# A change to a kernel

A Trainium2 kernel in raw Bass. Each change is traced through the code before it is run; then its result is given, and at the end why.

## The inputs

From the reference program:

~~~python
kernel_name = 'mk_adaln_d1_jaxref_r8_28a4c7'
_drawn_inputs = setup_inputs
def setup_inputs(seed: int=0):
    np.random.seed(seed)
    _w = jnp.asarray
    def _L0_attn_setup():
        import jax, jax.numpy as jnp
        import numpy as np
        EMBED_DIM = 256
        NUM_HEADS = 16
        HEAD_DIM = EMBED_DIM // NUM_HEADS
        KV_C = 64
        Q_C = 192
        B, S = (2, 256)
        SCALE = 1.0 / np.sqrt(HEAD_DIM)
        key = jax.random.key(seed)
        ks = jax.random.split(key, 6)
        init = lambda k, shape: jax.random.normal(k, shape, dtype=jnp.float32) / np.sqrt(shape[1])
        return {'x': jax.random.normal(ks[0], (B, S, EMBED_DIM), dtype=jnp.float32), 'w_dq': init(ks[1], (Q_C, EMBED_DIM)), 'w_uq': init(ks[2], (NUM_HEADS * HEAD_DIM, Q_C)), 'w_dkv': init(ks[3], (KV_C, EMBED_DIM)), 'w_ukv': init(ks[4], (2 * NUM_HEADS * HEAD_DIM, KV_C)), 'w_out': init(ks[5], (EMBED_DIM, EMBED_DIM))}
    _L0_attn_in = _L0_attn_setup()
    def _L0_ffn_setup():
        import jax, jax.numpy as jnp
        import numpy as np
        H = 256
        key = jax.random.key(seed)
        ks = jax.random.split(key, 10)
        s = 1.0 / np.sqrt(H)
        x = jax.random.normal(ks[0], (4, 256, H), dtype=jnp.float32)
        Wg = jax.random.uniform(ks[1], (2, H), jnp.float32, -s, s)
        W0a = jax.random.uniform(ks[2], (2 * H, H), jnp.float32, -s, s)
        b0a = jax.random.uniform(ks[3], (2 * H,), jnp.float32, -s, s)
        W0b = jax.random.uniform(ks[4], (H, 2 * H), jnp.float32, -s, s)
        b0b = jax.random.uniform(ks[5], (H,), jnp.float32, -s, s)
        W1a = jax.random.uniform(ks[6], (2 * H, H), jnp.float32, -s, s)
        b1a = jax.random.uniform(ks[7], (2 * H,), jnp.float32, -s, s)
        W1b = jax.random.uniform(ks[8], (H, 2 * H), jnp.float32, -s, s)
        b1b = jax.random.uniform(ks[9], (H,), jnp.float32, -s, s)
        return {'x': x, 'Wg': Wg, 'W0a': W0a, 'b0a': b0a, 'W0b': W0b, 'b0b': b0b, 'W1a': W1a, 'b1a': b1a, 'W1b': W1b, 'b1b': b1b}
    _L0_ffn_in = _L0_ffn_setup()
    _L0_c = _w((lambda *s: np.random.randn(*s).astype(np.float32) * 0.05)(16, 256))
    _L0_wmod = _w((lambda *s: np.random.randn(*s).astype(np.float32) * 0.05)(256, 6 * 256) * 256 ** (-0.5))
    _d = {'L0_attn_x': _L0_attn_in['x'], 'L0_attn_w_dq': _L0_attn_in['w_dq'], 'L0_attn_w_uq': _L0_attn_in['w_uq'], 'L0_attn_w_dkv': _L0_attn_in['w_dkv'], 'L0_attn_w_ukv': _L0_attn_in['w_ukv'], 'L0_attn_w_out': _L0_attn_in['w_out'], 'L0_ffn_Wg': _L0_ffn_in['Wg'], 'L0_ffn_W0a': _L0_ffn_in['W0a'], 'L0_ffn_b0a': _L0_ffn_in['b0a'], 'L0_ffn_W0b': _L0_ffn_in['W0b'], 'L0_ffn_b0b': _L0_ffn_in['b0b'], 'L0_ffn_W1a': _L0_ffn_in['W1a'], 'L0_ffn_b1a': _L0_ffn_in['b1a'], 'L0_ffn_W1b': _L0_ffn_in['W1b'], 'L0_ffn_b1b': _L0_ffn_in['b1b'], 'L0_c': _L0_c, 'L0_wmod': _L0_wmod}
    _x0 = _d['L0_attn_x']
    _d['L0_attn_x'] = jax.random.normal(jax.random.fold_in(jax.random.key(seed), 1), (16, 256, 256), dtype=_x0.dtype)
    del _x0
    return _d
def setup_inputs(seed=0):
    import zlib
    import numpy as np
    out = dict(_drawn_inputs(seed))
    spreads = {}
    factors = {'L0_ffn_b0a': 8.0, 'L0_ffn_b0b': 8.0, 'L0_ffn_b1a': 8.0, 'L0_ffn_b1b': 8.0}
    for name, (base, spread) in spreads.items():
        noise = np.random.default_rng([zlib.crc32(name.encode()), seed]).standard_normal(out[name].shape)
        drawn = base * np.exp(spread * noise) if base else spread * noise
        out[name] = jnp.asarray(drawn.astype(out[name].dtype))
    for name, factor in factors.items():
        out[name] = (out[name] * factor).astype(out[name].dtype)
    return out
~~~

## The kernel

This version passes the check below. Parts that the changes do not touch are left out, as marked.

~~~python
from contextlib import ExitStack
import concourse.bass as bass
from concourse import mybir
ALU = mybir.AluOpType
ACT = mybir.ActivationFunctionType
AX_X = mybir.AxisListType.X
F32 = mybir.dt.float32
F32R = mybir.dt.float32r
BF16 = mybir.dt.bfloat16
I32 = mybir.dt.int32
P = 128
EPS = 1e-5
# ... lines 13 to 19 left out
class Batch:
    def __init__(self, n, batches):
        self.n, self.pair, self.third = n, n % 2, n % 3
        self.turn = n // 2
        self.off = not 0 <= n < batches
# ... lines 25 to 27 left out
def block_kernel(nc, x, w_dq, w_uqT, w_dkvT, w_ukT, w_uvT, w_outT, wgT, waT, wbT, ba, bb, cT, wmod, out):
    NB, S, D = x.shape
# ... lines 30 to 34 left out
    TT = S // P
# ... lines 36 to 41 left out
    R = NSPLIT * HD
    RM = R + 3
    assert S == 2 * P and D == 2 * P and C == 64 and NH == 16 and F == 4 * D and NB % 2 == 0 and NB >= 8
    CH = 6
    LOADS = 16 * NSPLIT
    TOKENS = NB * S
    TS = 4 * P
    TJ = TS // P
    NT = TOKENS // TS + 1
    SLOTS = NT * TS
    ROW = 3 * D + 1
# ... lines 53 to 59 left out
    with ctx:
        ps_s = ctx.enter_context(nc.psum_tensor("ps_s", [P, 1024], F32))
        ps_t = ctx.enter_context(nc.psum_tensor("ps_t", [P, 1024], F32))
        ps_o = psum("ps_o")
        ps_a, ps_b, ps_c = psum("ps_a"), psum("ps_b"), psum("ps_c")
# ... lines 65 to 75 left out
        modT = sb("modT", [P, NB, 4])
        choice_w = sb("choice_w", [P, D])
        margin = sb("margin", [P, TT])
        firsts = sb("firsts", [P, NB * TT], BF16)
        count = sb("count", [P, NB * TT + 1], BF16)
        from_end = sb("from_end", [P, NB * TT])
# ... lines 82 to 84 left out
        slot = sb("slot", [P, NT * TJ])
        gap = sb("gap", [P, NT * TJ])
        in_gap = sb("in_gap", [P, NT * TJ])
        tile_start, tile_bit, tile_second = sb("tile_start", [P, NT]), sb("tile_bit", [P, NT]), sb("tile_second", [P, NT])
        n_first = sb("n_first", [P, 1])
# ... lines 90 to 96 stand in the diff
            return attention.enter_context(nc.sbuf_tensor(name, shape, dt))
        XR = 8
        qs, ks = ([early(f"{side}{i}", [RM, NH, S], BF16) for i in range(3)] for side in ("qs", "ks"))
        xs = early("xs", [P, XR * TT, D])
        wq = [early(f"wq{i}", [P, KT, D], F32R) for i in range(2)]
# ... lines 102 to 106 left out
        h32 = early("h32", [P, KT, S])
        h_hi, h_lo = early("h_hi", [P, KT, S], F32R), early("h_lo", [P, KT, S], F32R)
        parts_q, parts_k = early("parts_q", [P, 3, KT * S], BF16), early("parts_k", [P, 3, KT * S], BF16)
        rest_q, rest_k = early("rest_q", [P, KT * S]), early("rest_k", [P, KT * S])
        ckv = early("ckv", [P, S], F32R)
# ... lines 112 to 115 left out
        mx_rows = early("mx_rows", [3 * NH, S], BF16)
        p_all = early("p_all", [P, NH * (S + P)])
        p0 = p_all[:, 0:NH * S].rearrange("p (h s) -> p h s", h=NH)
        p1 = p_all[:, NH * S:].rearrange("p (h s) -> p h s", h=NH)
        oT = early("oT", [P, 4, S])
        rden = early("rden", [P, TT, NH])
        attn = early("attn", [P, TT, D])
        a_hi, a_lo = early("a_hi", [P, KT, S], F32R), early("a_lo", [P, KT, S], F32R)
# ... lines 124 to 126 left out
        comb = [early(f"comb{i}", [P, TT, ROW]) for i in range(2)]
# ... lines 128 to 131 left out
        rows_dram = nc.dram_tensor("mod_rows_scratch", (NB, 4 * D), F32, kind="Internal").ap()
        sorted_dram = nc.dram_tensor("sorted_scratch", (SLOTS, ROW), F32, kind="Internal").ap()
        raw = p_all[:]
        cuts = [KT * 6 * D, KT * D, KT * 2 * C, D]
        at = [sum(cuts[:i]) for i in range(5)]
# ... lines 137 to 141 left out
        flat = [c[:].rearrange("p t w -> p (t w)") for c in comb]
# ... lines 143 to 147 left out
        mod_rows = flat[1][0:NB, 0:4 * D].rearrange("p (r d) -> p r d", d=D)
        sign = flat[1][0:NB, 4 * D:6 * D].rearrange("p (r d) -> p r d", d=D)
# ... lines 150 to 153 left out
        hid_hi, hid_lo = sb("hid_hi", [P, FE, TS], F32R), sb("hid_lo", [P, FE, TS], F32R)
        hid = sb("hid", [P, FE, TS])
        g_hi, g_lo = sb("g_hi", [P, KT, TS], F32R), sb("g_lo", [P, KT, TS], F32R)
        tile_rows = [sb(f"tile_rows{i}", [P, TJ, ROW]) for i in range(TILES)]
# ... lines 158 to 163 left out
        rows_in0, rows_in1, last_in0, last_in1, q_in0, q_in1, k_in0, k_in1, maxrows_in = (sem(n) for n in
            "rows_in0 rows_in1 last_in0 last_in1 q_in0 q_in1 k_in0 k_in1 maxrows_in".split())
# ... lines 166 to 173 left out
        ot_done, rden_ready, attn_ready, at_done, a_hi_ready, a_lo_ready, op_done, gated_ready, x1_ready = (sem(n) for n in
            "ot_done rden_ready attn_ready at_done a_hi_ready a_lo_ready op_done gated_ready x1_ready".split())
        scaled_ready, g_ready, margin_ready, firsts_ready, count_ready, offset_ready, rank_done, pos_ready = (sem(n) for n in
            "scaled_ready g_ready margin_ready firsts_ready count_ready offset_ready rank_done pos_ready".split())
        number_ready, sorted0, sorted1, so_far_ready, fill_ready, filled = (sem(n) for n in
            "number_ready sorted0 sorted1 so_far_ready fill_ready filled".split())
# ... lines 180 to 190 left out
        q_in, k_in = (q_in0, q_in1), (k_in0, k_in1)
        splits = [(wdkv[0][:], wdkv[1][:], wdkv_raw), (wuk[0][:], wuk[1][:], wuk_raw), (wuv[0][:], wuv[1][:], wuv_raw),
                  (wq[0][:], wq[1][:], ps_a[:].rearrange("p (k f) -> p k f", k=KT)), (wout[0][:], wout[1][:], wout_raw),
                  (wa[0][:], wa[1][:], wa_raw), (wb[0][:, 0:FE, :], wb[1][:, 0:FE, :], wb_raw[0]),
                  (wb[0][:, FE:FT, :], wb[1][:, FE:FT, :], wb_raw[1])]
# ... lines 196 to 204 stand in the diff
            for s in range(NB + LAGS):
                step(lambda lag: Batch(s - lag, NB))
        def slots_of(b):
            return slice(TT * (b.n % XR), TT * (b.n % XR) + TT)
        block = ctx.enter_context(nc.Block())
        @block.sync
        def _(sp):
            x_rows = x.rearrange("b (t p) d -> p (b t) d", p=P)
            def load_x(b):
                if b.off:
                    return
                wait(sp, x1_ready, b.n - XR + 1)
                wait(sp, x_in[b.pair], 16 * b.turn)
                sp.dma_start(xs[:, slots_of(b), :], x_rows[:, TT * b.n:TT * b.n + TT, :]).then_inc(x_in[b.pair], 16)
# ... lines 219 to 221 left out
            def store_mod_rows(b):
# ... lines 223 to 225 left out
                sp.dma_start(rows_dram, flat[1][0:NB, 0:4 * D]).then_inc(mod_rows_stored, 16)
            def load_rows(b):
# ... lines 228 to 234 left out
                sp.dma_start(rows[b.pair][:].rearrange("p r d -> p (r d)"), rows_dram[b.n:b.n + 1, 0:3 * D].to_broadcast([P, 3 * D])
                             ).then_inc(rows_in[b.pair], 16)
            def load_last_gate(b):
                if b.off:
                    return
                if b.first:
                    sp.wait_ge(w_lo, ALL_SPLITS)
                wait(sp, put[b.pair], 32 * b.turn)
                for t in range(TT):
                    sp.dma_start(comb[b.pair][:, t, 2 * D:3 * D], rows_dram[b.n:b.n + 1, 3 * D:4 * D].to_broadcast([P, D])
                                 ).then_inc(last_in[b.pair], 16)
            def load_maxima(b):
                if b.off:
                    return
                sp.wait_ge(mt_ready, b.n + 1)
                sp.dma_start(qs[b.third][R:RM, :, :], mx_rows[:]).then_inc(maxrows_in, 16)
            def stack(b, part, side, parts, stacked, ready, done):
# ... lines 252 to 256 left out
                for n in range(NSPLIT):
                    if SPLITS[n][side] == part:
                        sp.dma_start(stacked[b.third][n * HD:(n + 1) * HD, :, :], parts[:, part, :]).then_inc(done[b.pair], 16)
# ... lines 260 to 263 left out
            load_x(Batch(0, NB))
# ... lines 265 to 274 left out
            load_x(Batch(1, NB))
            sp.dma_start(wmod_raw[:, :, 2 * D:6 * D], wmod_by_row[:, :, 2 * D:6 * D]).then_inc(mod_rest_in, 16)
            load_x(Batch(2, NB))
            def rest_of_weights(b):
# ... lines 279 to 283 left out
                    half = slice(k * F // 2, (k + 1) * F // 2)
                    if k == 1:
                        sp.wait_ge(consts_ready, CONSTS)
                    sp.dma_start(wb_raw[k], wbT[half, :].rearrange("(k p) f -> p k f", p=P)).then_inc(ffn_in, 16)
                sp.dma_start(wg_raw, wgT.rearrange("(o d) e -> o (d e)", o=1).to_broadcast([P, 2 * D])).then_inc(ffn_in, 16)
# ... lines 289 to 297 stand in the diff
                stack_k(at(1), 1)
# ... lines 299 to 305 stand in the diff
                return sorted_dram[i * TS:(i + 1) * TS, :].rearrange("(j p) w -> p j w", p=P)
            def load_g(i):
                if i >= NT:
                    return
                k = i % TILES
                wait(sp, out_stored[k], 16 * TJ * (i // TILES))
                sp.dma_start(tile_rows[k][:, :, 0:D], tile_source(i)[:, :, 0:D]).then_inc(g_in[k], 16)
            def load_rest(i):
                k = i % TILES
                sp.dma_start(tile_rows[k][:, :, D:ROW], tile_source(i)[:, :, D:ROW]).then_inc(rest_in[k], 16)
            for n in range(2):
                sp.wait_ge(put[n], 16 * NB)
# ... lines 318 to 324 left out
        def _(pe):
# ... lines 326 to 329 left out
            READERS = {
                "T1": ((h32_ready, 1, 1),), "Q": ((q1_ready, 1, 1), (qr_ready, 1, 1)), "CKV": ((ckv_ready, 1, 1),),
                "K": ((k1_ready, 1, 1), (kr_ready, 1, 1)), "V": ((v_ready, 1, 1),), "MT": ((mt_ready, 1, 1),),
                "PVa": ((o_ready, 2, 1),), "PVb": ((o_ready, 2, 2),), "OT0": ((attn_ready, 2, 2),), "OT1": ((attn_ready, 2, 1),),
                "AT": ((a_hi_ready, 1, 1), (a_lo_ready, 1, 1)), "OP": ((gated_ready, 1, 1),), "RANK": ((pos_ready, 1, 1),)}
# ... lines 335 to 340 left out
            def modulation():
                for w in range(2):
                    for f in range(KT):
                        block, col = w * KT + f, w * D + f * P
                        for k in range(KT):
                            mm = pe.matmul(ps_t[:, block * NB:(block + 1) * NB], wmod_raw[:, k, col:col + P],
# ... lines 347 to 351 left out
            def s_chunk(b, c):
                if b.off:
                    return
                if c == 0:
                    pe.wait_ge(q_in[b.pair], LOADS * (b.turn + 1))
                    pe.wait_ge(k_in[b.pair], LOADS * (b.turn + 1))
# ... lines 358 to 369 left out
            def st_chunk(b, c):
# ... lines 371 to 379 left out
                width = S - P * tile
                a_bank = 512 // width
                for h in range(n):
                    pe.matmul(ps_t[:, h * width:(h + 1) * width], ks[b.third][0:RM, h0 + h, tile * P:(tile + 1) * P],
                              qs[b.third][0:RM, h0 + h, tile * P:S], start=h % a_bank == 0, stop=False)
# ... lines 385 to 387 left out
            def values(b, g, *users):
                if b.off:
                    return
                if g == 0:
                    pe.wait_ge(v_ready, b.n + 1)
                pe.wait_ge(exp_done, CH * b.n + ST_OF_GROUP[g])
                bank_left(users)
                for n in range(4):
                    h = 4 * g + n
                    dst = BANK[("PVa", "PVb")[g // 2]][32 * n:32 * n + HD + 1, (g % 2) * S:(g % 2 + 1) * S]
                    pe.matmul(dst, v[b.third][:, 0, h, :], p0[:, h, :], start=True, stop=False)
                    mm = pe.matmul(dst[:, P:S], v[b.third][:, 1, h, :], p1[:, h, :], start=False, stop=True)
                mm.then_inc(pv_done, 1)
            def turn_values(b, t, *users):
                if b.off:
                    return
                pe.wait_ge(o_ready, 2 * (b.n + 1))
                bank_left(users)
                for g in range(4):
                    mm = pe.transpose(BANK[f"OT{t}"][:, g * P:(g + 1) * P], oT[:, g, t * P:(t + 1) * P], ident[:])
                mm.then_inc(ot_done, 1)
            def turn(dst, src, done):
                for k in range(KT):
                    for t in range(TT):
                        mm = pe.transpose(dst[:, k * S + t * P:k * S + (t + 1) * P], src[:, t, k * P:(k + 1) * P], ident[:])
                mm.then_inc(done, 1)
            def turn_z1(b, *users):
                if b.off or b.first:
                    return
                pe.wait_ge(z1_ready, b.n + 1)
                bank_left(users)
                turn(BANK["T1"], z1, t1_done)
            def turn_attn(b, *users):
                if b.off:
                    return
                pe.wait_ge(attn_ready, 2 * (b.n + 1))
                bank_left(users)
                turn(BANK["AT"], attn, at_done)
            def turn_maxima(b, *users):
                if b.off:
                    return
                pe.wait_ge(max_split, 4 * (b.n + 1))
                bank_left(users)
                wait_alone(pe)
                for t in range(TT):
                    mm = pe.transpose(mt_out[:, t * P:(t + 1) * P], mx_parts[:, t, :, :].rearrange("p c h -> p (c h)"), ident_b[:])
                mm.then_inc(mt_done, 1)
            def project_q(b, *users):
                if b.off:
                    return
                pe.wait_ge(h_hi_ready, b.n + 1)
                pe.wait_ge(h_lo_ready, b.n + 1)
                bank_left(users)
                for n in range(KT):
                    for k in range(KT):
                        cols = slice(n * P, (n + 1) * P)
                        mm = product(BANK["Q"][:, n * S:(n + 1) * S], (wq[0][:, k, cols], wq[1][:, k, cols]),
                                     (h_hi[:, k, :], h_lo[:, k, :]), k == 0, k == KT - 1)
                mm.then_inc(q_done, 1)
            def compress(b, *users):
                if b.off:
                    return
                pe.wait_ge(h_hi_ready, b.n + 1)
                pe.wait_ge(h_lo_ready, b.n + 1)
                bank_left(users)
                for k in range(KT):
                    mm = product(BANK["CKV"][:, 0:S], (wdkv[0][:, k, :], wdkv[1][:, k, :]), (h_hi[:, k, :], h_lo[:, k, :]),
                                 k == 0, k == KT - 1)
                mm.then_inc(ckv_done, 1)
            def expand_k(b, *users):
                if b.off:
                    return
                pe.wait_ge(ckv_ready, b.n + 1)
                bank_left(users)
                for n in range(KT):
                    for w in range(2):
                        mm = pe.matmul(BANK["K"][:, n * S:(n + 1) * S], wuk[w][:, n * P:(n + 1) * P], ckv[:], start=w == 0, stop=w == 1)
                mm.then_inc(k_done, 1)
            def expand_v(b, *users):
# ... lines 467 to 470 left out
                for t in range(TT):
                    for w in range(2):
                        mm = pe.matmul(BANK["V"][:, t * D:(t + 1) * D], ckv[:, t * P:(t + 1) * P], wuv[w][:], start=w == 0, stop=w == 1)
                mm.then_inc(v_done, 1)
            def project_out(b, *users):
# ... lines 476 to 482 left out
                for t in range(TT):
                    tok = slice(t * P, (t + 1) * P)
                    for k in range(KT):
                        mm = product(BANK["OP"][:, t * D:(t + 1) * D], (a_hi[:, k, tok], a_lo[:, k, tok]),
                                     (wout[0][:, k, :], wout[1][:, k, :]), k == 0, k == KT - 1)
                mm.then_inc(op_done, 1)
            def rank(b, *users):
                if b.off:
                    return
                pe.wait_ge(firsts_ready, b.n + 1)
                pe.wait_ge(count_ready, 2 * (b.n + 1))
                bank_left(users)
                pe.matmul(BANK["RANK"][:, 0:TT], below_b[:], firsts[:, TT * b.n:TT * b.n + TT], start=True, stop=False)
                pe.matmul(BANK["RANK"][:, 0:TT], ones_b[:], count[:, TT * b.n:TT * b.n + TT], start=False, stop=False)
                pe.matmul(BANK["RANK"][:, TT:TT + 1], ones_b[:], count[:, TT * (b.n + 1):TT * (b.n + 1) + 1], start=False, stop=True
                          ).then_inc(rank_done, 1)
# ... lines 499 to 502 left out
            for n in range(KT):
                for k in range(2):
                    mm = pe.matmul(ps_a[:, n * D:(n + 1) * D], wdq_raw[0:QROWS, k, n * P:(n + 1) * P], wuq_raw[0:QROWS, k, :],
# ... lines 506 to 510 left out
            turn(BANK["T1"], z1, t1_done)
            pe.wait_ge(mod_rest_in, 16)
            for n, block in enumerate((2, 5, 3, 4)):
                for k in range(KT):
                    mm = pe.matmul(ps_s[0:NB, n * D:(n + 1) * D], c_silu[:, k, :], wmod_raw[:, k, block * D:(block + 1) * D],
                                   start=k == 0, stop=k == KT - 1)
            mm.then_inc(mod_done, 1)
# ... lines 518 to 549 stand in the diff
            pe.matmul(ps_o[:, 0:1], ones_b[:], count[:, NB * TT:NB * TT + 1], start=True, stop=True).then_inc(total_done, 1)
            UP = (ps_o, ps_a, ps_b, ps_c)
            def turn_tile(i):
                if i >= NT:
                    return
                pe.wait_ge(g_in[i % TILES], 16 * (i // TILES + 1))
                for k in range(KT):
                    for j in range(TJ):
                        mm = pe.transpose(ps_t[:, k * TS + j * P:k * TS + (j + 1) * P], tile_rows[i % TILES][:, j, k * P:(k + 1) * P], ident[:])
# ... lines 559 to 594 left out
        def _(act):
# ... lines 596 to 609 left out
            def values_copy(b, half):
# ... lines 611 to 614 left out
                act.activation(oT[:, 2 * half:2 * half + 2, :], BANK[("PVa", "PVb")[half]][:].rearrange("p (g s) -> p g s", g=2),
                               ACT.Copy).then_inc(o_ready, 1)
            def modulate(b):
                if b.off:
                    return
                act.wait_ge(t1_done, b.n + 1)
                wait(act, h_lo_ready, b.n)
                if b.first:
                    act.wait_ge(modt_ready, 1)
                for k in range(KT):
                    ins = act.activation(h32[:, k, :], BANK["T1"][:, k * S:(k + 1) * S], ACT.Identity,
                                         bias=modT[:, b.n:b.n + 1, k], scale=modT[:, b.n:b.n + 1, 2 + k])
                ins.then_inc(h32_ready, 1)
# ... lines 628 to 634 left out
            def attn_hi(b):
# ... lines 636 to 639 left out
                act.activation(a_hi[:].rearrange("p k s -> p (k s)"), BANK["AT"][:], ACT.Copy).then_inc(a_hi_ready, 1)
            def first_part(b, src, parts, done, rest_ready, stack_in, ready):
# ... lines 642 to 645 left out
                wait(act, stack_in[1 - b.pair], LOADS * (b.turn + b.pair))
# ... lines 647 to 652 left out
            def q_first(b):
                first_part(b, BANK["Q"], parts_q, q_done, qr_ready, q_in, q1_ready)
            def k_first(b):
                first_part(b, BANK["K"], parts_k, k_done, kr_ready, k_in, k1_ready)
            def q_second(b):
                second_part(b, parts_q, rest_q, qr_ready, q2_ready)
            def k_second(b):
                second_part(b, parts_k, rest_k, kr_ready, k2_ready)
            def ckv_hi(b):
                if b.off:
                    return
                act.wait_ge(ckv_done, b.n + 1)
                wait(act, k_done, b.n)
                wait(act, v_done, b.n)
                act.activation(ckv[:], BANK["CKV"][:, 0:S], ACT.Copy).then_inc(ckv_hi_ready, 1)
            def v_copy(b):
                if b.off:
                    return
                act.wait_ge(v_done, b.n + 1)
                if b.n < 3:
                    act.wait_ge(blank, b.n + 2)
                wait(act, pv_done, 4 * (b.n - 2))
                act.activation(v[b.third][:, :, :, 0:HD], BANK["V"][:].rearrange("p (t h e) -> p t h e", t=TT, h=NH), ACT.Copy).then_inc(v_ready, 1)
            def maxima_rows(b):
                if b.off:
                    return
                act.wait_ge(mt_done, b.n + 1)
                wait(act, maxrows_in, 16 * b.n)
                act.activation(mx_rows[:], BANK["MT"][0:3 * NH, 0:P].bitcast(BF16), ACT.Copy).then_inc(mt_ready, 1)
            def exponentials(b, c):
                if b.off:
                    return
                act.wait_ge(st_done, CH * b.n + c + 1)
                wait(act, pv_done, 4 * (b.n - 1) + (2, 1, 2, 4, 3, 4)[c])
                if b.first and c == 0:
                    act.wait_ge(w_lo, ALL_SPLITS)
# ... lines 689 to 712 stand in the diff
            act.activation(hid[:, 0, 0:1], gelu_args[:, 0, 0:1], ACT.Gelu)
            act.wait_ge(mask_ready, 1)
            mask = act.value_load(second_mask[0:1, 0:1], min_val=0, max_val=(1 << NT) - 1)
            def expert(i):
                return (mask >> i) & 1
# ... lines 718 to 755 left out
        def _(dve):
# ... lines 757 to 771 left out
            def first_stats(b):
                if b.off:
                    return
                stats(b, 0, xs[:, slots_of(b), :], x_in[b.pair], 16 * (b.turn + 1))
            def second_stats(b):
                if b.off:
                    return
                stats(b, 1, comb[b.pair][:, :, D:2 * D], x1_ready, b.n + 1)
            def normalise(b):
# ... lines 781 to 784 left out
                for t in range(TT):
                    ins = dve.tensor_scalar(z1[:, t, :], xs[:, slots_of(b), :][:, t, :], ln_mv[0][:, t, 0:1], ln_rs[0][:, t:t + 1],
                                            ALU.subtract, ALU.mult)
                ins.then_inc(z1_ready, 1)
            def modulate_2(b):
                if b.off:
                    return
                dve.wait_ge(rows_in[b.pair], 16 * (b.turn + 1))
                dve.wait_ge(mv2, TT * (b.n + 1))
                wait(dve, x1_ready, b.n + 1)
                for t in range(TT):
                    dve.scalar_tensor_tensor(out=z2[:, t, :], in0=comb[b.pair][:, t, D:2 * D], scalar=ln_mv[1][:, t, 0:1],
                                             in1=rows[b.pair][:, 2, :], op0=ALU.subtract, op1=ALU.mult).then_inc(scaled_ready, 1)
                dve.wait_ge(rs2, b.n + 1)
                for t in range(TT):
                    dve.wait_ge(scaled_ready, TT * b.n + t + 1)
                    ins = dve.scalar_tensor_tensor(out=comb[b.pair][:, t, 0:D], in0=z2[:, t, :], scalar=ln_rs[1][:, t:t + 1],
                                                   in1=rows[b.pair][:, 1, :], op0=ALU.mult, op1=ALU.add)
                ins.then_inc(g_ready, 1)
            def choose_expert(b):
# ... lines 805 to 808 left out
                for t in range(TT):
                    ins = dve.tensor_tensor_reduce(out=z2[:, t, :], in0=comb[b.pair][:, t, 0:D], in1=choice_w[:], scale=1.0, scalar=0.0,
# ... lines 811 to 821 left out
                    dve.tensor_tensor(count[:, col + t + 1:col + t + 2], count[:, col + t:col + t + 1], firsts[:, col + t:col + t + 1],
                                      ALU.add).then_inc(count_ready, 1)
            def place(b):
                if b.off:
                    return
# ... lines 827 to 833 stand in the diff
                    dve.tensor_scalar(fill_slot[:], slot[:, 0:FILLS], n_so_far[:], None, ALU.add).then_inc(fill_ready, 1)
                dve.tensor_tensor(pos[b.pair][:], BANK["RANK"][:, 0:TT], offset[:], ALU.add).then_inc(pos_ready, 1)
            def low_parts(some):
                for n in some:
                    hi, lo, src = splits[n]
                    dve.wait_ge(w_hi, n + 1)
                    dve.tensor_tensor(lo, src, hi.bitcast(F32), ALU.subtract).then_inc(w_lo, 1)
            def take_modulation():
                blocks = ps_t[:, 0:2 * KT * NB].rearrange("p (w k b) -> p w k b", w=2, k=KT)
# ... lines 843 to 847 left out
            def rest_of_modulation(b):
# ... lines 849 to 851 left out
                made = ps_s[0:NB, :].rearrange("p (r d) -> p r d", d=D)
# ... lines 853 to 878 left out
            dve.memset(ps_o[:], 0.0).then_inc(blank, 1)
            dve.memset(count[:, 0:1], 0.0).then_inc(blank, 1)
            first_stats(Batch(0, NB))
            take_modulation()
            normalise(Batch(0, NB))
            low_parts(range(FRONT_SPLITS))
            def row_max(b, c):
                if b.off:
                    return
                dve.wait_ge(s_done, CH * b.n + c + 1)
                if c == 0:
                    wait(dve, max_split, 4 * b.n)
                if c < 2:
                    dst, n = mx[:, 0, 8 * c:8 * c + 8], 8
                else:
                    dst, n = mx[:, 1, 4 * c - 8:4 * c - 4], 4
                dve.tensor_reduce(dst, ps_s[:].rearrange("p (h k) -> p h k", h=n), AX_X, ALU.max).then_inc(max_done, 1)
# ... lines 896 to 908 left out
            def divide(b, t):
                if b.off:
                    return
                src = BANK[f"OT{t}"][:].rearrange("p (h e) -> p h e", h=NH)
# ... lines 913 to 925 left out
            def q_rest(b):
                part_rest(b, BANK["Q"], parts_q, rest_q, q_done, q1_ready, qr_ready, q3_ready)
            def k_rest(b):
                part_rest(b, BANK["K"], parts_k, rest_k, k_done, k1_ready, kr_ready, k3_ready)
            def attn_low(b):
# ... lines 931 to 934 left out
                dve.tensor_tensor(a_lo[:].rearrange("p k s -> p (k s)"), BANK["AT"][:], a_hi[:].rearrange("p k s -> p (k s)").bitcast(F32),
                                  ALU.subtract).then_inc(a_lo_ready, 1)
            def gate_attn(b):
                if b.off:
                    return
                dve.wait_ge(op_done, b.n + 1)
                dve.wait_ge(rows_in[b.pair], 16 * (b.turn + 1))
                wait(dve, x1_ready, b.n)
                wait(dve, margin_ready, b.n)
                for t in range(TT):
                    ins = dve.tensor_tensor(gated[:, t, :], BANK["OP"][:, t * D:(t + 1) * D], rows[b.pair][:, 0, :], ALU.mult)
                ins.then_inc(gated_ready, 1)
            def ckv_low(b):
# ... lines 948 to 950 left out
                dve.tensor_tensor(ckv[C:2 * C, :], BANK["CKV"][C:2 * C, 0:S], ckv[C:2 * C, :].bitcast(F32), ALU.subtract).then_inc(ckv_ready, 1)
            def later_stats(b):
                if not b.first:
                    first_stats(b)
            def later_normalise(b):
                if not b.first:
# ... lines 957 to 981 stand in the diff
            UP = (ps_o, ps_a, ps_b, ps_c)
            dve.wait_ge(total_done, 1)
            dve.tensor_copy(n_first[:], ps_o[:, 0:1]).then_inc(total_ready, 1)
            dve.wait_ge(total_ready, 1)
# ... lines 986 to 991 left out
            dve.tensor_scalar(gap[:], slot[:], n_first[:], float(TS), ALU.subtract, ALU.is_lt).then_inc(gap_ready, 1)
# ... lines 993 to 1003 left out
            def tile_low(i):
                if i >= NT:
                    return
                dve.wait_ge(g_hi_ready, i + 1)
                dve.tensor_tensor(g_lo[:].rearrange("p k s -> p (k s)"), ps_t[:], g_hi[:].rearrange("p k s -> p (k s)").bitcast(F32), ALU.subtract
                                  ).then_inc(g_lo_ready, 1)
            def target_rows(i):
# ... lines 1011 to 1017 left out
                dve.scalar_tensor_tensor(out=row_of[i % 2][:], in0=in_gap[:, TJ * i:TJ * i + TJ], scalar=float(NO_ROW),
                                         in1=tile_rows[i % TILES][:, :, ROW - 1].bitcast(I32), op0=ALU.mult, op1=ALU.max).then_inc(row_of_ready, 1)
# ... lines 1020 to 1034 left out
            def gate(i, q):
                if i < 0:
                    return
                some = half_rows(i, q)
                dve.wait_ge(y_ready, 2 * i + q + 1)
                dve.wait_ge(rest_in[i % TILES], 16 * (i // TILES + 1))
                dve.tensor_tensor(some[:, :, 0:D], some[:, :, 0:D], some[:, :, 2 * D:3 * D], ALU.mult).then_inc(y_gated, 1)
            up_weights(0)
            tile_low(0)
            for i in range(NT):
# ... lines 1045 to 1062 stand in the diff
        @block.gpsimd
        def _(pool):
            def triangle(dst, fill, steps, by_row, base):
                return pool.affine_select(out=dst, in_=dst, compare_op=ALU.is_ge, fill=fill, base=base,
                                          pattern=[[steps, P]], channel_multiplier=by_row)
# ... lines 1068 to 1083 left out
            def inverse_deviation(b, n):
                if b.off:
                    return
                ve, rs = ln_ve[n], ln_rs[n]
                s_ve, s_rs, used = ((ve1, rs1, z1_ready), (ve2, rs2, g_ready))[n]
                pool.wait_ge(s_ve, b.n + 1)
                wait(pool, used, b.n)
                pool.tensor_tensor(rs[:], ve[:], neg_half[:], ALU.pow).then_inc(s_rs, 1)
            def add_attn(b):
                if b.off:
                    return
                pool.wait_ge(gated_ready, b.n + 1)
                wait(pool, put[b.pair], 32 * b.turn)
                if b.n < 2:
                    pool.wait_ge(mod_rows_stored, 16)
                    pool.wait_ge(w_lo, ALL_SPLITS)
                wait_alone(pool)
                pool.tensor_tensor(comb[b.pair][:, :, D:2 * D], gated[:], xs[:, slots_of(b), :], ALU.add).then_inc(x1_ready, 1)
            def number_rows(b):
                if b.off:
                    return
                wait(pool, put[b.pair], 32 * b.turn)
                if b.n < 2:
                    pool.wait_ge(mod_rows_stored, 16)
                    pool.wait_ge(w_lo, ALL_SPLITS)
                pool.iota(comb[b.pair][:, :, ROW - 1].bitcast(I32), [[P, TT]], base=S * b.n, channel_multiplier=1).then_inc(number_ready, 1)
            def put_rows(b):
                if b.off:
                    return
                pool.wait_ge(pos_ready, b.n + 1)
                pool.wait_ge(g_ready, b.n + 1)
# ... lines 1115 to 1127 stand in the diff
                    pool.indirect_dma_start(sorted_dram, bass.IndirectOffsetOnAxis(ap=fill_slot[:, m:m + 1], axis=0),
                                            comb[b.pair][:, m % TT, :], None).then_inc(filled, 16)
            def h_low(b):
                if b.off:
                    return
                pool.wait_ge(h_hi_ready, b.n + 1)
                pool.tensor_tensor(h_lo[:], h32[:], h_hi[:].bitcast(F32), ALU.subtract).then_inc(h_lo_ready, 1)
            def q_third(b):
                if b.off:
                    return
# ... lines 1138 to 1145 left out
            inverse_deviation(Batch(0, NB), 0)
# ... lines 1147 to 1150 left out
            pool.iota(ints[:, 0:NB * TT], [[-P, NB * TT]], base=SLOTS - 1, channel_multiplier=-1).then_inc(tables_made, 1)
            pool.wait_ge(tables_made, 1)
            pool.tensor_copy(from_end[:], ints[:, 0:NB * TT]).then_inc(tables_made, 1)
# ... lines 1154 to 1158 left out
            pool.iota(ints[:, 0:NT], [[TS, NT]], base=0, channel_multiplier=0).then_inc(tables_made, 1)
            pool.wait_ge(tables_made, 5)
            pool.tensor_copy(tile_start[:], ints[:, 0:NT]).then_inc(tables_made, 1)
            for i in range(NT):
                ins = pool.memset(tile_bit[:, i:i + 1], float(1 << i))
            ins.then_inc(tables_made, 1)
            def later_inverse(b):
# ... lines 1166 to 1180 stand in the diff
                some = tile_rows[i % TILES][:, 2 * q:2 * q + 2, :]
                pool.wait_ge(y_gated, 2 * i + q + 1)
                pool.tensor_tensor(some[:, :, 0:D], some[:, :, 0:D], some[:, :, D:2 * D], ALU.add).then_inc(out_ready, 1)
            def put_half(i, q):
                pool.wait_ge(out_ready, 2 * i + q + 1)
# ... lines 1186 to 1219 left out
~~~

## The check

Each version is built for the chip and then run in the instruction-level simulator with its race detector on. The run must end, and the outputs must be finite and agree with the reference within bounds. A version can fail by a data race, a semaphore race, a deadlock, NaN or inf, wrong values, a read of memory that it has not written, or a refusal by the build. The simulator fills memory that was never written with NaN and refuses most reads of bytes that still belong to an earlier tile.

## Change 1, to the kernel above

~~~diff
--- before.py
+++ after.py
@@ -90,7 +90,8 @@
         second_bits, second_mask = sb("second_bits", [P, 1]), sb("second_mask", [P, 1], I32)
         row_of = [sb(f"row_of{i}", [P, TJ], I32) for i in range(2)]
         n_so_far = sb("n_so_far", [P, 1])
-        FILLS = (TS + S) // P
+        FILL_BATCH = NB - 3
+        FILLS = (TS + (NB - 1 - FILL_BATCH) * S) // P
         fill_slot = sb("fill_slot", [P, FILLS], I32)
         attention = ctx.enter_context(ExitStack())
         def early(name, shape, dt=F32):
@@ -196,9 +197,9 @@
         FRONT_SPLITS, BACK_SPLITS, ALL_SPLITS = 4, 5, len(splits)
         ST = ((1, 0, 8), (0, 0, 4), (0, 4, 4), (1, 8, 8), (0, 8, 4), (0, 12, 4))
         ST_OF_GROUP = (2, 3, 5, 6)
-        BANK = dict(T1=ps_c, Q=ps_b, CKV=ps_o, K=ps_c, V=ps_b, MT=ps_a, OT0=ps_a, OT1=ps_c, AT=ps_a, OP=ps_a, RANK=ps_c,
-                    PVa=ps_o, PVb=ps_b)
-        LAGS = 5
+        BANK = dict(CKV=ps_a, K=ps_a, OT1=ps_a, AT=ps_a, T1=ps_b, Q=ps_b, V=ps_b, MT=ps_c, RANK=ps_c, OT0=ps_c, OP=ps_c,
+                    PVa=ps_o, PVb=ps_o)
+        LAGS = 6
         CONSTS = 13
         TABLES = 7
         def pipeline(step):
@@ -289,9 +290,9 @@
                 sp.dma_start(bias_a[:], ba).then_inc(ffn_in, 16)
                 sp.dma_start(bias_b[:], bb.to_broadcast([P, 2 * D])).then_inc(ffn_in, 16)
             def step(at):
-                load_maxima(at(3))
                 rest_of_weights(at(0))
                 stack_q(at(1), 0)
+                load_maxima(at(3))
                 stack_q(at(1), 1)
                 stack_k(at(1), 0)
                 stack_q(at(1), 2)
@@ -299,7 +300,7 @@
                 stack_k(at(1), 2)
                 store_mod_rows(at(1))
                 load_rows(at(3))
-                load_last_gate(at(4))
+                load_last_gate(at(5))
                 prefetch_x(at(-2))
             pipeline(step)
             def tile_source(i):
@@ -518,32 +519,32 @@
             pe.wait_ge(w_lo, FRONT_SPLITS)
             def step(at):
                 s_chunk(at(2), 0)
-                compress(at(1), ("PVa", at(4)), ("CKV", at(2)))
-                turn_maxima(at(3), ("OP", at(5)), ("OT0", at(5)), ("MT", at(4)))
-                turn_values(at(4), 1, ("RANK", at(6)), ("T1", at(1)), ("K", at(2)))
-                project_q(at(1), ("PVb", at(4)), ("V", at(2)))
-                turn_values(at(4), 0, ("MT", at(3)), ("OP", at(5)))
+                st_chunk(at(4), 4)
+                compress(at(1), ("AT", at(5)), ("K", at(2)))
+                project_q(at(1), ("T1", at(1)))
                 s_chunk(at(2), 1)
-                expand_k(at(1), ("OT1", at(4)), ("T1", at(1)))
+                turn_maxima(at(3), ("OP", at(5)), ("MT", at(4)))
+                st_chunk(at(4), 5)
+                values(at(4), 2, ("PVa", at(4)))
+                expand_k(at(1), ("CKV", at(1)))
+                rank(at(6), ("MT", at(3)), ("OP", at(5)), ("RANK", at(7)))
+                s_chunk(at(2), 2)
+                values(at(4), 3)
                 st_chunk(at(3), 0)
-                turn_attn(at(4), ("OT0", at(4)))
-                s_chunk(at(2), 2)
-                st_chunk(at(3), 1)
                 expand_v(at(1), ("Q", at(1)))
                 s_chunk(at(2), 3)
+                turn_values(at(4), 1, ("K", at(1)), ("AT", at(5)))
+                turn_values(at(4), 0, ("RANK", at(6)), ("MT", at(3)), ("OP", at(5)))
+                st_chunk(at(3), 1)
+                turn_z1(at(0), ("V", at(1)))
+                s_chunk(at(2), 4)
+                turn_attn(at(4), ("OT1", at(4)))
                 st_chunk(at(3), 2)
-                turn_z1(at(0), ("K", at(1)))
-                project_out(at(4), ("AT", at(4)))
-                s_chunk(at(2), 4)
+                values(at(3), 0, ("PVb", at(4)))
+                s_chunk(at(2), 5)
                 st_chunk(at(3), 3)
-                values(at(3), 0, ("CKV", at(1)), ("PVa", at(4)))
-                rank(at(5), ("T1", at(0)), ("K", at(1)), ("OT1", at(4)), ("RANK", at(6)))
-                s_chunk(at(2), 5)
-                st_chunk(at(3), 4)
                 values(at(3), 1)
-                st_chunk(at(3), 5)
-                values(at(3), 2, ("V", at(1)), ("PVb", at(4)))
-                values(at(3), 3)
+                project_out(at(4), ("OT0", at(4)))
             mt_out = BANK["MT"][0:3 * NH, 0:P].bitcast(BF16)
             pipeline(step)
             pe.wait_ge(pos_ready, NB)
@@ -689,24 +690,24 @@
                 tile, h0, n = ST[c]
                 act.activation((p0, p1)[tile][:, h0:h0 + n, :], ps_t[:].rearrange("p (h s) -> p h s", h=n), ACT.Exp, scale=SCALE).then_inc(exp_done, 1)
             def step(at):
+                exponentials(at(4), 4)
+                ckv_hi(at(1))
+                q_first(at(1))
+                maxima_rows(at(3))
+                exponentials(at(4), 5)
+                q_second(at(1))
+                k_first(at(1))
                 values_copy(at(4), 1)
-                ckv_hi(at(1))
-                maxima_rows(at(3))
-                q_first(at(1))
-                k_first(at(1))
                 exponentials(at(3), 0)
-                q_second(at(1))
+                v_copy(at(1))
+                k_second(at(1))
+                exponentials(at(3), 1)
+                modulate(at(0))
                 attn_hi(at(4))
-                exponentials(at(3), 1)
-                k_second(at(1))
-                v_copy(at(1))
                 exponentials(at(3), 2)
-                modulate(at(0))
                 h_high(at(0))
                 exponentials(at(3), 3)
-                exponentials(at(3), 4)
                 values_copy(at(3), 0)
-                exponentials(at(3), 5)
                 rest_of_weights(at(1))
             pipeline(step)
             UP = (ps_o, ps_a, ps_b, ps_c)
@@ -827,7 +828,7 @@
                 dve.wait_ge(rank_done, b.n + 1)
                 dve.wait_ge(offset_ready, b.n + 1)
                 wait(dve, put[b.pair], 32 * b.turn)
-                if b.n == NB - 2:
+                if b.n == FILL_BATCH:
                     dve.wait_ge(tables_made, TABLES)
                     dve.tensor_copy(n_so_far[:], BANK["RANK"][:, TT:TT + 1]).then_inc(so_far_ready, 1)
                     dve.wait_ge(so_far_ready, 1)
@@ -957,25 +958,25 @@
                     normalise(b)
             def step(at):
                 row_max(at(2), 0)
+                gate_attn(at(5))
+                later_stats(at(0))
                 ckv_low(at(1))
+                row_max(at(2), 1)
+                q_rest(at(1))
+                later_normalise(at(0))
+                row_max(at(2), 2)
+                place(at(6))
+                k_rest(at(1))
+                second_stats(at(5))
+                row_max(at(2), 3)
                 divide(at(4), 1)
                 divide(at(4), 0)
-                q_rest(at(1))
-                row_max(at(2), 1)
-                later_stats(at(0))
-                k_rest(at(1))
-                later_normalise(at(0))
-                row_max(at(2), 2)
+                row_max(at(2), 4)
                 attn_low(at(4))
-                second_stats(at(5))
-                row_max(at(2), 3)
                 modulate_2(at(5))
-                choose_expert(at(5))
-                row_max(at(2), 4)
-                gate_attn(at(4))
-                place(at(5))
                 row_max(at(2), 5)
                 split_maxima(at(2))
+                choose_expert(at(5))
                 rest_of_modulation(at(0))
                 rest_of_weights(at(1))
             pipeline(step)
@@ -1045,18 +1046,18 @@
                 add_bias(i - 1, 0)
                 add_bias(i - 1, 1)
                 hidden(i, 0)
-                gate(i - 1, 0)
                 hidden(i, 1)
                 hidden_low(i, 0)
-                gate(i - 1, 1)
                 hidden(i, 2)
                 hidden_low(i, 1)
                 hidden(i, 3)
                 hidden_low(i, 2)
                 hidden_low(i, 3)
                 up_weights(i + 1)
+                tile_low(i + 1)
+                gate(i - 1, 0)
+                gate(i - 1, 1)
                 target_rows(i)
-                tile_low(i + 1)
             for q in range(2):
                 add_bias(NT - 1, q)
                 gate(NT - 1, q)
@@ -1115,13 +1116,13 @@
                 pool.wait_ge(number_ready, b.n + 1)
                 pool.wait_ge(last_in[b.pair], 32 * (b.turn + 1))
                 pool.wait_ge(x1_ready, b.n + 1)
-                if b.n == NB - 1:
+                if b.n == FILL_BATCH + 1:
                     pool.wait_ge(filled, 16 * FILLS)
                 for t in range(TT):
                     pool.indirect_dma_start(sorted_dram, bass.IndirectOffsetOnAxis(ap=pos[b.pair][:, t:t + 1], axis=0),
                                             comb[b.pair][:, t, :], None).then_inc(put[b.pair], 16)
             def fill_gap(b):
-                if b.off or b.n != NB - 2:
+                if b.off or b.n != FILL_BATCH:
                     return
                 pool.wait_ge(fill_ready, 1)
                 for m in range(FILLS):
@@ -1166,15 +1167,15 @@
                 if not b.first:
                     inverse_deviation(b, 0)
             def step(at):
+                add_attn(at(5))
                 later_inverse(at(0))
                 q_third(at(1))
+                put_rows(at(6))
+                inverse_deviation(at(5), 1)
                 k_third(at(1))
-                inverse_deviation(at(5), 1)
+                number_rows(at(5))
                 h_low(at(0))
-                number_rows(at(4))
-                add_attn(at(4))
-                put_rows(at(5))
-                fill_gap(at(5))
+                fill_gap(at(6))
             pipeline(step)
             out_rows = out.rearrange("b s d -> (b s) d")
             def finish_half(i, q):
~~~

### Trace

1. The diff, hunk by hunk.
   - Fill constants: `FILL_BATCH = NB - 3`, and new `FILLS` and `fill_slot` width.
   - `BANK` is remapped over `ps_a`, `ps_b`, `ps_c`, `ps_o`; `LAGS` goes 5 to 6.
   - SP: `load_maxima(at(3))` moves after `stack_q(at(1), 0)`; `load_last_gate` moves to `at(5)`.
   - PE: the step is reordered; `st_chunk` 4, 5 and `values` 2, 3 move to `at(4)`, and `rank` to `at(6)`.
   - ACT: the step is reordered to match.
   - DVE: `place` tests `FILL_BATCH`; `gate_attn` moves to `at(5)`, `place` to `at(6)`; `gate` and `tile_low` move in the tile loop.
   - Pool: the filled wait and `fill_gap` test `FILL_BATCH`; `add_attn` and `number_rows` move to `at(5)`, `put_rows` and `fill_gap` to `at(6)`.

2. Fill arithmetic. The input is (16, 256, 256), so NB = 16, S = 256, TS = 512, NT = 9, SLOTS = 4608. FILL_BATCH = 13 and FILLS = (512 + 2·256)/128 = 8. After batch 13, 3584 tokens are placed. Firsts end at n and seconds begin at 4608 − (3584 − n) = n + 1024. Eight fills of 128 rows cover exactly n to n + 1023. `slot[:, 0:FILLS]` takes 8 of 36 columns. The count and width are correct.

3. Does the fill precede the real rows that land in the gap? Batches 14 and 15 write there. `if b.n == FILL_BATCH + 1: pool.wait_ge(filled, 16 * FILLS)` makes batch 14 wait for 128, all eight DMAs, and batch 15 is issued after it on Pool. The DRAM destination is ordered by that line.

4. Bank `ps_o`: PVa and PVb now share it. `values(at(4), 2, ("PVa", at(4)))` waits for `o_ready` 2n+1, incremented by the previous step's `values_copy(at(3), 0)`. `values(at(3), 0, ("PVb", at(4)))` waits for both copies of the older batch; ACT's `values_copy(at(4), 1)` comes before `exponentials(at(3), 0)`. Group 1 writes under the same ownership as group 0. Closed by those user tuples.

5. Banks `ps_a`, `ps_b`, `ps_c`. On `ps_a` the cycle is CKV(1), K(1), OT1(4), AT(4), then CKV again with `("AT", at(5))`; each entry names its predecessor. On `ps_b` it is Q(1) after T1(1), V(1) after Q(1), T1(0) after V(1). On `ps_c` it is MT(3) after OP(5), RANK(6) after MT(3), OT0(4) after RANK(6), OP(4) after OT0(4). `project_q` takes `("T1", at(1))`, met by the previous step's `modulate`. No missing predecessor appears.

6. Can the split of the exponentials stall? ACT opens with chunk 4 of batch s−4, which PE issues second, after `s_chunk(at(2), 0)`. Chunk 5 follows `project_q` and `turn_maxima`; ACT offers `ckv_hi`, `q_first`, `maxima_rows` before it. Chunk 3 of batch s−3 wants `pv_done` 4(b−1)+4, given by `values(at(4), 3)` earlier in the step. `v_copy` for s−1 wants 4(s−3), also given by `values(at(4), 3)`. The order is consistent.

7. Does `gate_attn(at(5))` block PE? Batch s−5's `op_done` comes at the end of PE's previous step, DVE runs it second, and `turn_maxima` waits for its `gated_ready`. Before it DVE needs only `s_chunk(at(2), 0)`, PE's first item. `place(at(6))` needs `rank`, which needs `maxima_rows`, whose inputs come from the previous step. No cycle. The waits inside `stack` and `st_chunk` are left out.

8. The x ring. `load_x` of batch s+2 waits for `x1_ready` s−5, covering batch s−6, the occupant of that slot. With `add_attn` at lag 5 this is met in the previous step. Closed.

9. What do the fill DMAs read, and who writes it next? `pool.indirect_dma_start(sorted_dram, ..., comb[b.pair][:, m % TT, :], None).then_inc(filled, 16)` reads whole rows of `comb`. For batch 13, `pair` = 1, so the source is `comb[1]`. The earlier fill batch was 14, in `comb[0]`, with no batch 16 to reuse it. Now batch 15 reuses `comb[1]`. Does each of its writers wait for `filled`?

10. SP writer: `load_last_gate(at(5))` at step 20 has b = 15, turn = 7. Its wait is `wait(sp, put[b.pair], 32 * b.turn)`, so `put[1]` ≥ 224. The seven odd batches 1 to 13 give 7·32 = 224 through `put_rows` alone; fills increment `filled`, not `put`. At step 20 the stacks, `load_maxima`, `load_rows` and `prefetch_x` name batches that are off or beyond NB. SP therefore writes `comb[1][:, t, 2*D:3*D]` with no wait on `filled`.

11. Pool order at step 19: `put_rows(13)`, `inverse_deviation(14)`, `number_rows(14)`, then `fill_gap(13)`. The fills are issued after the puts, on another semaphore, so `put[1]` = 224 can arrive before the eight fills finish reading, or even before they start. The Trainium skill's DMA page says that nothing orders DMAs across the 16 engines and that the author's ordering is the completion semaphore.

12. Pool writer: step 20 starts with `add_attn(at(5))`, b = 15. It also waits for `put[1]` ≥ 224 and then writes `comb[1][:, :, D:2*D]`. The wait for `filled` ≥ 128 stands in `put_rows(14)`, later in the same step. Issue order on Pool does not finish the earlier DMA reads. `number_rows(15)` comes after `put_rows(14)`, so that writer is ordered; `add_attn(15)` is not shown to be. The body of `wait_alone` is left out, but it cannot order the SP write of step 10.

13. Would values suffer? Fill rows are finite in any mixture and the gap rows are masked by `in_gap` with `NO_ROW`, so the result may stay correct. The overlap of read and write on `comb[1]` columns 2D to 3D remains unordered.

14. Tile loop: `tile_low(i + 1)` now precedes the two gates. `tile_low` waits for `g_hi_ready`, `gate` for `y_ready` and `rest_in`. The ACT and PE tile bodies are left out, so a stall there cannot be confirmed or excluded.

15. Weighing. The gap sizes, bank hand-overs and pipeline order hold where printed. The fault is the move of the fill from batch 14 to batch 13: its source `comb[1]` is reused by batch 15, while the SP gate load waits only for `put[1]`. It is met near step 20, before the tile loop. The forecast is a data race on `comb[1]` between the fill DMAs' reads and batch 15's writes.

Verdict before the run: it fails with a data race (chance of passing: 6 in 100).

### Result

The version failed with a data race.

~~~text
RaceCondition: Single-core race (core 0)
WRITE(comb1) without proper synchronization with prior op READ(comb1) that updates filled to 112, but this WRITE only waited on filled >= 0. Both are SDMA packets (numbered per (queue, engine) ring, over the whole run, in the order their producers registered them): prior is packets on SWDGE queue 0 (qPoolDynamic) engines 0,1,2,3,4,5,6,7,8,9,10,11,12,13,14,15 (#34 on engine 0); current is packets on HWDGE queue of SP (qSPDynamicHW) engines 0,1,2,3,4,5,6,7,8,9,10,11,12,13,14,15 (#289 on engine 0): different DMA queues, and nothing but a waited semaphore orders packets across queues. Remedy: wait [cut]
Prior Instruction I-9915 :  PL DMACopy out=[dt.float32@sorted_scratch_set:[[769, 4608], [1, 769]]] in=[dt.float32@comb1_set:[[1538, 128], [1, 769]], dt.int32@fill_slot_set+6:[[8, 128], [1, 1]], R[Pool_last_index_9913]] queue=qPoolDynamic mode=Copy oob_is_err=True cce_op=AluOpType.bypass single_packet=False ant_dge_precooked=False  update:S[filled]+=16
Current Instruction I-682 :  SP DMACopy wait:S[sorted1]>=224 out=[dt.float32@comb1_set+512:[[1538, 128], [1, 256]]] in=[dt.float32@mod_rows_scratch_set+16128:[[0, 128], [1, 256]]] queue=qSPDynamicHW mode=Copy oob_is_err=True cce_op=AluOpType.bypass single_packet=False ant_dge_precooked=True  update:S[last_in1]+=16
~~~

## Trying a fix

Steps 10 to 12 found it: SP's `last_in1` load (offset 512 = 2*D, batch 15) waits only for `sorted1` >= 224, while a fill still reads `comb1`, its completion bringing `filled` to 112. The Pool write in `add_attn` needs the same wait for 128.

~~~diff
--- before.py
+++ after.py
@@ -241,4 +241,6 @@
                 if b.first:
                     sp.wait_ge(w_lo, ALL_SPLITS)
+                if b.n == FILL_BATCH + 2:
+                    sp.wait_ge(filled, 16 * FILLS)
                 wait(sp, put[b.pair], 32 * b.turn)
                 for t in range(TT):
@@ -1095,4 +1097,6 @@
                     return
                 pool.wait_ge(gated_ready, b.n + 1)
+                if b.n == FILL_BATCH + 2:
+                    pool.wait_ge(filled, 16 * FILLS)
                 wait(pool, put[b.pair], 32 * b.turn)
                 if b.n < 2:
~~~

Both first writers of `comb[1]` for batch 15 now wait for 128, the full total of eight fills. `modulate_2` follows through `x1_ready`, and `number_rows` follows on Pool. Pool issues the fills in step 19, before either new wait in step 20, so no cycle arises. The remaining risk is a fault that the race hid, chiefly in the tile loop, where `tile_low(i + 1)` precedes the gates and rests on left-out lines and the value of `TILES`. Chance of passing: 85 in 100.

The patched version passed the check.

The passing run confirms that the two waits close the race and that no second fault stood behind it; the patched version was not run on a chip. The patch cures the fault. It gives up the overlap of the fills with batch 15's gate load and `add_attn`. The wait on `filled` in `put_rows(14)` now follows an equal one on Pool. Another mend would fill from memory that no later batch rewrites. The `add_attn` hunk was not tested alone.

## Why change 1 failed

As the message puts it, nothing but a waited semaphore orders packets across queues, and the Trainium skill's DMA page names the completion semaphore as the author's ordering. Before the change batch 14 filled from `comb[0]`, and with no batch 16 nothing wrote that buffer again while the attention pipeline ran, so the usual wait on `put` was enough there.

On a chip the overlap is real, but likely harmless: it mixes finite words in filler rows, which `in_gap` and `NO_ROW` redirect (not run).

The trace in hindsight. Steps 9 to 11 decided it and hold. Step 7 has one false phrase, on `maxima_rows`: "whose inputs come from the previous step". It reads `BANK["MT"]`, written by `turn_maxima(at(3))` in the same step; of the waits printed in `turn_maxima`, `max_split` is met earlier. No cycle follows.

Step 12's second writer, `add_attn(15)`, is not in the message; the patched version makes it wait too. The trace does not name a third writer, DVE's `modulate_2(15)`, which writes columns 0 to 255 of `comb[1]`. It was ordered already in change 1: before that write it waits for `rs2` ≥ 16, and Pool's `inverse_deviation(15, 1)` raises `rs2` to 16 only after `put_rows(14)` has waited for `filled` ≥ 128.

Step 14 rested on left-out lines, and steps 7 and 12 left bodies open. The patched version keeps the bank map, pipeline order and tile loop, so the simulator accepts them. Step 13's view of the values was not run separately.

To carry over. When a DMA that reads a rotating buffer moves to another batch and signals its own semaphore, check that every next writer of that buffer, on every queue, is ordered behind that semaphore and not only behind the buffer's usual one.
